# A change to a kernel

A Trainium2 kernel in raw Bass. Each change is traced through the code before it is run; then its result is given, and at the end why.

## The inputs

From the reference program:

~~~python
kernel_name = 'mk_conv_attn_hybrid_d2_conv_nhwc256_r4_748602'
~~~

The reference program's inputs, by name, type and shape:

~~~text
x: float32 [8, 16, 16, 64]
L0_conv_om_kernel: float32 [3, 3, 64, 27]
L0_conv_om_bias: float32 [27]
L0_conv_kernel: float32 [576, 64]
L0_conv_bias: float32 [1, 1, 1, 64]
L1_attn_ln_gamma: float32 [64]
L1_attn_ln_beta: float32 [64]
L1_attn_f_in_proj_w: float32 [256, 64]
L1_attn_f_conv_w: float32 [128, 1, 4]
L1_attn_f_conv_b: float32 [128]
L1_attn_f_x_proj_w: float32 [48, 128]
L1_attn_f_dt_proj_w: float32 [128, 16]
L1_attn_f_dt_proj_b: float32 [128]
L1_attn_f_A_log: float32 [128, 16]
L1_attn_f_D: float32 [128]
L1_attn_f_out_proj_w: float32 [64, 128]
L1_attn_b_in_proj_w: float32 [256, 64]
L1_attn_b_conv_w: float32 [128, 1, 4]
L1_attn_b_conv_b: float32 [128]
L1_attn_b_x_proj_w: float32 [48, 128]
L1_attn_b_dt_proj_w: float32 [128, 16]
L1_attn_b_dt_proj_b: float32 [128]
L1_attn_b_A_log: float32 [128, 16]
L1_attn_b_D: float32 [128]
L1_attn_b_out_proj_w: float32 [64, 128]
L1_ffn_W_gat: float32 [64, 16]
L1_ffn_att_src: float32 [4, 4]
L1_ffn_att_dst: float32 [4, 4]
L1_ffn_b_gat: float32 [16]
L1_ffn_ln_gamma: float32 [16]
L1_ffn_ln_beta: float32 [16]
L1_ffn_W1: float32 [4, 64, 128]
L1_ffn_b1: float32 [4, 128]
L1_ffn_W2: float32 [4, 128, 64]
L1_ffn_b2: float32 [4, 64]
L1_ffn_edge_index: int32 [2, 262144]
~~~

## The kernel

This version passes the check below. Parts that the changes do not touch are left out, as marked.

~~~python
from contextlib import ExitStack
import concourse.bass as bass
from concourse import mybir
P = 128
BATCH, HEIGHT, WIDTH, C = 8, 16, 16, 64
SEQ = HEIGHT * WIDTH
T = BATCH * SEQ
NT = T // P
K2 = 9
OM = 3 * K2
OMW = 32
DI, DS, DTR, TAPS = 128, 16, 16, 4
SEQP = SEQ + 2 * (TAPS - 1)
HALF = T // 2
# ... lines 15 to 28 left out
CAP = 56
# ... lines 30 to 32 left out
TPQ = NT // OMQ
DVE_TAPS = [5, 4] + [3] * (NT - 2)
NPO = T // P
# ... lines 36 to 42 left out
HEADS, EXP = 4, 4
HE = HEADS * EXP
ROW = HE + HEADS
# ... lines 46 to 57 stand in the diff
F32 = mybir.dt.float32
BF16 = mybir.dt.bfloat16
I32 = mybir.dt.int32
# ... lines 61 to 74 left out
def program(nc, a, out):
    with ExitStack() as ctx:
        def sb(name, shape, dt=F32):
            return ctx.enter_context(nc.sbuf_tensor(name, shape, dt))
        def sem(name):
            return ctx.enter_context(nc.semaphore(name))
        ps = ctx.enter_context(nc.psum_tensor("ps", [P, 8, 512], F32))
        def banks(lo, n, parts=P):
            return ps[0:parts, lo:lo + n, :].rearrange("p b n -> p (b n)")
        class Arena:
            def __init__(self, name, words):
                self.mem, self.words, self.top = sb(name, [P, words]), words, 0
            def __call__(self, n, dt=F32, parts=P):
                lo, words = self.top, n if dt != BF16 else (n + 1) // 2
# ... lines 89 to 92 left out
        ident = sb("ident", [P, P])
# ... lines 94 to 103 left out
        sel = sb("sel", [96, 32], BF16)
# ... lines 105 to 118 left out
        neg_a = [sb(f"neg_a{d}", [P, DS]) for d in range(2)]
        diag_d = [sb(f"diag_d{d}", [P, P]) for d in range(2)]
        o_w = [sb(f"o_w{d}", [P, FOLD]) for d in range(2)]
# ... lines 122 to 148 left out
        slot = sb("slot", [P, CAP])
# ... lines 150 to 176 left out
        fold = hr_words[:, 0:2 * FOLD]
# ... lines 178 to 190 left out
        ar = Arena("arena", 26800)
# ... lines 192 to 198 left out
        ar.top = 0
# ... lines 200 to 206 left out
        ar.top = 0
# ... lines 208 to 210 left out
        ar.top = 0
# ... lines 212 to 216 left out
        assert ar.top <= (HI + LO) * HCH // 2
        ar.top = wy_end
        cw_b = [ar(TAPS * DI).rearrange("p (k c) -> p k c", k=TAPS) for _ in range(2)]
        om_t = s_t[1].rearrange("p n q -> p (n q)")[:, 0:TPQ * P]
        ar.top = 0
        xnt = ar(BATCH * SEQP).rearrange("p (b s) -> p b s", b=BATCH)
        x0_at = ar.top
        xs, zs, dtv, uu = ([ar(T)] for _ in range(4))
        bc3 = [ar(T, BF16) for _ in range(2)]
        wg_t = xs[0][0:HE, 0:2 * C]
        loop_at = ar.top
        da = [ar(HALF) for _ in range(2)]
        hh = [ar(HALF) for _ in range(2)]
        gg = [ar(HALF) for _ in range(2)]
        x1_at = ar.top
        for x in (xs, zs, dtv, uu):
            x.append(ar(T))
        ar.top = loop_at
# ... lines 235 to 240 stand in the diff
        hid = [ar(HID * 8) for _ in range(2)]
        assert ar.top <= x0_at + 2 * T
        ar.top = x0_at + 2 * T
        a_e, b_e = (ar(HEADS * NPO * W).rearrange("p (h j w) -> p h j w", h=HEADS, j=NPO) for _ in range(2))
        eo = ar(NPO // 2 * EXP * C).rearrange("p (j e c) -> p j e c", j=NPO // 2, e=EXP)
        assert ar.top <= x1_at
        diff_t = b_e.rearrange("p h j w -> p (h j w)")[:, 0:T // 2]
        left_p = b_e.rearrange("p h j w -> p (h j w)")[:, 0:EXP * NPO * LW].rearrange("p (x j w) -> p x j w", x=EXP, j=NPO)
        ar.top = x1_at
        left_w = ar(HEADS * NPO * LW).rearrange("p (h j w) -> p h j w", h=HEADS, j=NPO)
        assert ar.top <= x1_at + T
# ... lines 252 to 254 left out
        def chunk_exp(wc):
            return banks(2, 2)[:, 0:HEADS * NPO * wc].rearrange("p (h j w) -> p h j w", h=HEADS, j=NPO)
# ... lines 257 to 260 left out
        ar.top = x1_at + T
        prod = ar(HE * NPO * WC_MAX)
        ar.top = x1_at + 2 * T
# ... lines 264 to 268 left out
        br = Arena("arena2", 10528)
        xpad = br(BATCH * (HEIGHT + 2) * (WIDTH + 2)).rearrange("p (b y x) -> p b y x", b=BATCH, x=WIDTH + 2)
        xc = br(T, parts=C).rearrange("p (b q) -> p b q", b=BATCH)
        wx = br(NT * K2 * WIDTH).rearrange("p (t k x) -> p t k x", t=NT, k=K2)
        xn2 = wx.rearrange("p t k x -> p (t k x)")[:, 0:NT * 2 * C].rearrange("p (t r c) -> p t r c", t=NT, r=2)
        s2_at = br.top
        s_buf.append(br(K2 * SEQ).rearrange("p (k y x) -> p k y x", k=K2, x=WIDTH))
        s_rows = [b.rearrange("p k y x -> p k (y x)") for b in s_buf]
        br.top = 0
        own_end = CAP * P // 2
        br.top = s2_at - 512
        sp_ln.append(br(T))
        sp_c.append(br(T))
        assert br.top <= br.words
        br.top = 0
        cs = [br(HALF) for _ in range(2)]
        bx = br(HALF)
        assert br.top <= own_end
        br.top = 0
        b2_rest = br(EXP * C, parts=64)
        b2_part = br(EXP * C, BF16, parts=96)
        br.top = own_end
# ... lines 291 to 301 stand in the diff
            ompad_ready omt_psum omt_ready om_ready om_read off_ready abs_step wx_ready
            hat_ready s_ready s2_ready st_psum st_ready xk_psum xk_ready conv_out t1_ready
            onehot_ready onehot_used hist_ready hist_out hist_back
            ln_var ln_std res_ready res_out res_back xn_ready xn2_ready xnt_psum xnt_ready taps_ready
# ... lines 306 to 312 stand in the diff
        s = {n: sem(n) for n in names}
        block = ctx.enter_context(nc.Block())
        PRE = ("f_", "b_")
        edge_v = a["edges"].rearrange("r (p e) -> r p e", p=P)
        @block.sync
        def _(sp):
# ... lines 319 to 325 left out
            sp.dma_start(b_om[:], a["om_bias"].to_broadcast([P, OM])).then_inc(s["wconv_in"], 16)
            sp.dma_start(w_cv[:], a["kernel"].rearrange("(k c) n -> c k n", c=C)).then_inc(s["wconv_in"], 16)
            sp.dma_start(b_cv[:], a["bias"].to_broadcast([P, C])).then_inc(s["wconv_in"], 16)
# ... lines 329 to 331 left out
            for d, pre in enumerate(PRE):
                sp.dma_start(cw_b[d], a[pre + "conv_w"].to_broadcast([P, TAPS * DI])
# ... lines 334 to 336 left out
            for d, pre in enumerate(PRE):
                sp.dma_start(vec[d][:], a[pre + "vec"]).then_inc(s["wmamba_in"], 16)
                sp.dma_start(xd_w[d][:], a[pre + "xd_w"]).then_inc(s["wmamba_in"], 16)
                for r in range(3):
                    sp.dma_start(xp_w[d][:, 32 * r:32 * r + 32], a[pre + "xp_w"][:, DTR:DTR + 2 * DS]).then_inc(s["wmamba_in"], 16)
                sp.dma_start(dp_w[d][:], a[pre + "dp_w"]).then_inc(s["wmamba_in"], 16)
                sp.dma_start(neg_a[d][:], a[pre + "a_log"]).then_inc(s["wmamba_in"], 16)
                sp.dma_start(o_w[d][:, 0:C], a[pre + "o_w"]).then_inc(s["wmamba_in"], 16)
# ... lines 345 to 351 left out
            sp.dma_start(b2[:], a["b2"].to_broadcast([96, EXP * C])).then_inc(s["wffn_in"], 16)
            sp.dma_start(att[:].rearrange("p a n -> p (a n)"), a["att"].to_broadcast([P, 2 * HE])).then_inc(s["att_in"], 16)
            sp.dma_start(rows16[:].rearrange("p a n -> p (a n)"), a["rows16"].to_broadcast([P, 3 * HE])).then_inc(s["att_in"], 16)
# ... lines 355 to 361 left out
            sp.wait_ge(s["xn_ready"], NT // TPQ)
            sp.dma_start(resb, res_d.rearrange("(p j) c -> p j c", p=P)).then_inc(s["res_back"], 16)
            sp.wait_ge(s["hist_ready"], 1)
# ... lines 365 to 370 stand in the diff
            sp.dma_start(last[:], tab_d[LAST:T, :].to_broadcast([P, ROW])).then_inc(s["last_in"], 16)
            out_v = out.rearrange("(p j) c -> p j c", p=P)
            sp.wait_ge(s["late_ready"], 1)
            sp.dma_start(out_v[:, NPO // 2:NPO], t2[:, NPO // 2:NPO]).then_inc(s["out_done"], 16)
            sp.wait_ge(s["out2_ready"], 1)
            sp.dma_start(out_v[:, 0:POOL_NODES], t2[:, 0:POOL_NODES]).then_inc(s["out_done"], 16)
            sp.wait_ge(s["out_ready"], 1)
            sp.dma_start(out_v[:, POOL_NODES:NPO // 2], t2[:, POOL_NODES:NPO // 2]).then_inc(s["out_done"], 16)
            sp.wait_ge(s["out_done"], 48)
        @block.gpsimd
        def _(g):
            k = Link(g, s["pool_step"])
            k(g.memset(ident[:], 0.0))
            k(g.affine_select(out=ident[:], in_=ident[:], compare_op=ALU.not_equal, fill=1.0, base=0,
                              pattern=[[-1, P]], channel_multiplier=1))
            g.sem_inc(s["ident_ready"], 1)
# ... lines 387 to 420 left out
            def tap_weights(d):
                for r in range(2):
                    rr, tap = slice(C * r, C * r + C), (r if d == 0 else 1 - r)
                    g.tensor_tensor(w_tap[d][rr], in_w[d][rr, 0:DI].unsqueeze(1).to_broadcast([C, TAPS // 2, DI]), cw_b[d][rr, tap:TAPS:2, :],
# ... lines 425 to 428 left out
            g.tensor_tensor(x_tok[:], x_tok[:], b_cv[:].unsqueeze(1).to_broadcast([P, NT, C]), ALU.add).then_inc(s["xb_ready"], 1)
            for i in range(NT):
# ... lines 431 to 434 left out
                kk, nk = slice(DVE_TAPS[i], K2), K2 - DVE_TAPS[i]
                g.tensor_tensor(s_buf[i % 2][:, kk], wy[:, i, kk].unsqueeze(3).to_broadcast([P, nk, HEIGHT, WIDTH]),
                                wx[:, i, kk].unsqueeze(2).to_broadcast([P, nk, HEIGHT, WIDTH]), ALU.mult).then_inc(s["s2_ready"], 1)
# ... lines 438 to 441 left out
                elif i == 5:
                    tap_weights(1)
                elif i == 7:
                    g.wait_ge(s["wmamba_in"], WMAMBA)
# ... lines 446 to 477 stand in the diff
            with g.If(rounds > 0):
                g.wait_ge(s["tab_out"], 16)
                with g.Fori(0, rounds) as r:
                    with g.Fori(0, 8) as c:
# ... lines 482 to 485 left out
                        g.indirect_dma_start(out=left_row[:, 0:ROW], out_offset=None, in_=tab_d,
                                             in_offset=bass.IndirectOffsetOnAxis(ap=left_idx[:, 0:1], axis=0)).then_inc(s["left_row_in"], 16)
# ... lines 488 to 494 left out
                        g.dma_start(left_all.rearrange("p e r -> p (e r)"), left_d.to_broadcast([P, P * (ROW + 1)])).then_inc(s["left_in"], 16)
# ... lines 496 to 498 left out
            for w in range(W):
                g.indirect_dma_start(out=nb[:, w, :], out_offset=None, in_=tab_d,
                                     in_offset=bass.IndirectOffsetOnAxis(ap=src_idx[:, w:w + 1], axis=0)).then_inc(s[f"nb_in{sum(w >= x for x in W_AT[1:])}"], 16)
# ... lines 502 to 508 left out
            g.tensor_tensor(t2[:, jj], t2[:, jj], eo[:, jj, 1, :], ALU.add).then_inc(s["out2_ready"], 1)
        @block.tensor
        def _(pe):
# ... lines 512 to 572 left out
            def hist_chunk(ch):
                pe.wait_ge(s["onehot_ready"], ch + 1)
                for e in range(0, CHUNKS[ch][1], 4):
                    for q in range(4):
                        m = pe.matmul(ps[32 * q:32 * q + 32, 4, 0:LO], one_hi[:, :, e + q], one_lo[:, :, e + q],
                                      start=(ch == 0 and e == 0), stop=(ch == len(CHUNKS) - 1 and e == CHUNKS[ch][1] - 4),
                                      tile_position=(0, 32 * q))
# ... lines 580 to 590 left out
            for i in range(NT):
# ... lines 592 to 611 left out
                elif i == NT - 1:
                    pe.wait_ge(s["fold_ready"], 5)
                    for d in range(2):
                        pe.matmul(ps[:, 7, 256 + 32 * d:256 + 32 * d + ROW], o_wt[d], fold[0:C, C:FOLD], start=True, stop=True).then_inc(s["fold_psum"], 1)
# ... lines 616 to 630 left out
            pe.wait_ge(s["ell_read"], 1)
            pe.transpose(ps[0:1, 4, 3 * P:4 * P], nleft[:, 0:1], ident[:]).then_inc(s["left_psum"], 1)
# ... lines 633 to 664 left out
            def project_z(d):
                for hf in range(2):
# ... lines 667 to 671 left out
                    for q in (2 * hf, 2 * hf + 1):
                        m = pe.matmul(ps[:, 4 * d + q, :], in_w[d][0:C, DI:2 * DI], xnt[0:C, 2 * q:2 * q + 2, TAPS - 1:TAPS - 1 + SEQ],
                                      start=True, stop=True)
                    m.then_inc(s["z_psum"], 1)
            def project_bc_dt(d):
                for hf in range(2):
# ... lines 678 to 681 left out
                    else:
                        pe.wait_ge(s["rest_t_ready"], 1)
# ... lines 684 to 691 left out
            pe.wait_ge(s["dtw_ready"], 2)
            project_bc_dt(0)
            project_x(1)
# ... lines 695 to 781 stand in the diff
                if jp % 4 == 0:
                    pe.wait_ge(s["v_ready"], 8 + 8 * (jp // 4))
                m = pe.transpose(ps[:, 6 + jp // 4, (jp % 4) * P:(jp % 4) * P + P], v_tok[:, 2 * jp:2 * jp + 2, :].rearrange("p j c -> p (j c)"), ident[:])
                if jp % 4 == 3:
                    m.then_inc(s["vt_psum"], 1)
            def expert_bias(h):
                if h:
                    pe.wait_ge(s["eo_read"], 2)
                for bank in (0, 1, 4, 5):
                    pe.matmul(ps[:, bank, :], sel[:, 0:1].to_broadcast([96, P]), b2_part.unsqueeze(1).to_broadcast([96, 2, EXP * C]),
                              start=True, stop=True)
            def expert_out(n):
# ... lines 794 to 797 left out
                for jl in range(8):
                    o = 256 * (jl % 2) + C * e
                    at = 512 * (jl % 2) + P * (jl // 2)
                    m = pe.matmul(ps[:, 4 * (jl // 4) + (jl % 4) // 2, o:o + C], hid[n % 2][:, at:at + P], w2[:, e, :],
                                  start=False, stop=True, skip_group_check=True)
# ... lines 803 to 818 left out
        def _(act):
# ... lines 820 to 825 left out
            for b in range(BATCH):
                f(xpad[C:P, b, 1:1 + HEIGHT, 0:WIDTH], ps[C:P, b // 2, (b % 2) * SEQ:(b % 2) * SEQ + SEQ].rearrange("p (y x) -> p y x", x=WIDTH),
                  ACT.Identity, scale=gnv[C:P, 1, b:b + 1], bias=gnv[C:P, 2, b:b + 1]).then_inc(s["xhat2_ready"], 1)
            act.wait_ge(s["xhat_ready"], BATCH)
            f(xc.rearrange("p b (y x) -> p b y x", x=WIDTH), xpad[0:C, :, 1:1 + HEIGHT, 1:1 + WIDTH], ACT.Copy).then_inc(s["xc_ready"], 1)
            f(pause[:, 3:4], ident[:, 0:1], ACT.Sigmoid)
            act.wait_ge(s["omt_psum"], 1)
            f(om_t, ps[:, 4, :], ACT.Copy).then_inc(s["omt_ready"], 1)
# ... lines 834 to 843 left out
            def xk_copy(n):
# ... lines 845 to 848 left out
                f(xk[b % 2][:, tau, 288 * hf:288 * hf + 288], ps[:, 7, 0:288], ACT.Copy).then_inc(s["xk_ready"], 1)
# ... lines 850 to 857 left out
            for i in range(NT):
                if i >= 2:
                    act.wait_ge(s["conv_out"], i - 1)
                for q in range(3):
                    n = 3 * i + q
                    act.wait_ge(s["st_psum"], n + 1)
                    f(s_t[i % 2][:, 6 * q:6 * q + 6, :].rearrange("p n q -> p (n q)"), banks(2 * (n % 2), 2)[:, 0:6 * P], ACT.Copy).then_inc(s["st_ready"], 1)
# ... lines 865 to 868 left out
                if i == NT - 2:
                    act.wait_ge(s["fold_psum"], 2)
                    f(wg_t, ps[0:HE, 7, 0:2 * C], ACT.Copy).then_inc(s["fold_ready"], 1)
                    for r in range(2):
                        rr, at = slice(C * r, C * r + C), FOLD * r + C
                        f(fold[rr, at:at + HE], ps[rr, 7, 192:192 + HE], ACT.Copy).then_inc(s["fold_ready"], 1)
# ... lines 875 to 878 left out
                if i == NT - 2:
                    act.wait_ge(s["fold_psum"], 3)
                    for r in range(2):
                        rr, at = slice(C * r, C * r + C), FOLD * r + C + HE
                        f(fold[rr, at:at + HEADS], ps[rr, 7, 192 + HE:192 + ROW], ACT.Copy).then_inc(s["fold_ready"], 1)
                elif i == NT - 1:
                    act.wait_ge(s["fold_psum"], 5)
                    for d in range(2):
                        f(o_w[d][:, C:FOLD], ps[:, 7, 256 + 32 * d:256 + 32 * d + ROW], ACT.Copy).then_inc(s["fold_ready"], 1)
# ... lines 888 to 890 left out
            for part in range(2):
# ... lines 892 to 894 left out
                f(xn2[:, sl, 1, :], x_tok[:, sl], ACT.Copy).then_inc(s["xn2_ready"], 1)
# ... lines 896 to 899 left out
            act.wait_ge(s["da_zero"], 1)
            for part in range(2):
                act.wait_ge(s["xnt_psum"], part + 1)
                bb = slice(0, 6) if part == 0 else slice(6, 8)
                for r in range(2):
                    rr = slice(C * r, C * r + C)
                    f(xnt[rr, bb, TAPS - 1 - r:TAPS - 1 - r + SEQ], ps[rr, 3 * part:3 + part, :].rearrange("p b n -> p (b n)").rearrange("p (b s) -> p b s", s=SEQ),
                      ACT.Identity, scale=gb[rr, 0:1], bias=gb[rr, 1:2]).then_inc(s["xnt_ready"], 1)
            act.wait_ge(s["wmamba_in"], WMAMBA)
            for d in range(2):
                f(neg_a[d][:], neg_a[d][:], ACT.Exp).then_inc(s["nega_ready"], 1)
            for d in range(2):
                act.wait_ge(s["nega_ready"], d + 1)
                f(neg_a[d][:], neg_a[d][:], ACT.Copy, scale=-1.0).then_inc(s["nega_ready"], 1)
            for d in range(2):
                act.wait_ge(s["dtw_psum"], 2)
                f(dt_w[d][:], ps[:, 7, DI * d:DI * d + DI], ACT.Copy).then_inc(s["dtw_ready"], 1)
            cols = [slice(HALF * hf, HALF * hf + HALF) for hf in range(2)]
            def silu_z(d):
                for hf in range(2):
                    act.wait_ge(s["z_psum"], 2 * d + hf + 1)
                    f(zs[d][:, cols[hf]], banks(4 * d + 2 * hf, 2), ACT.Silu).then_inc(s["z_ready"], 1)
            for d in range(2):
                for hf in range(2):
                    act.wait_ge(s["xs_psum"], 2 * d + hf + 1)
                    f(xs[d][:, cols[hf]], banks(4 * d + 2 * hf, 2), ACT.Silu, bias=vec[d][:, 0:1]).then_inc(s["xs_ready"], 1)
                    if d == 0 and hf == 0:
                        act.wait_ge(s["look_read"], 1)
                        act.wait_ge(s["rest_t_psum"], 1)
                        f(res_t.rearrange("p a q -> p (a q)"), banks(4, 2), ACT.Copy).then_inc(s["rest_t_ready"], 1)
                for hf in range(2):
                    act.wait_ge(s["dbc_psum"], 2 * d + hf + 1)
                    f(bc3[d][0:96, cols[hf]], banks(4 - 4 * d + 2 * hf, 2, 96), ACT.Copy).then_inc(s["hi_ready"], 1)
                for hf in range(2):
                    act.wait_ge(s["dt_psum"], 2 * d + hf + 1)
                    if d == 0:
                        f(dtv[d][:, cols[hf]], banks(2 * hf, 2), ACT.Relu, bias=vec[d][:, 1:2]).then_inc(s["sp_relu"], 1)
                    f(uu[d][:, cols[hf]], banks(4 * d + 2 * hf, 2), ACT.Abs, bias=vec[d][:, 1:2]).then_inc(s["sp_abs"], 1)
                act.wait_ge(s["sp_abs"], 2 * d + 2)
                f(uu[d], uu[d], ACT.Exp, scale=-1.0).then_inc(s["sp_exp"], 1)
                act.wait_ge(s["sp_exp"], d + 1)
# ... lines 941 to 973 stand in the diff
            for q in range(2):
                act.wait_ge(s["vt_psum"], q + 1)
                f(vt[:, 512 * q:512 * q + 512], ps[:, 6 + q, :], ACT.Copy).then_inc(s["vt_ready"], 1)
            def hidden(n):
# ... lines 978 to 981 left out
                f(hid[n % 2], banks(6, 2), ACT.Gelu, bias=b1[:, e:e + 1]).then_inc(s["hid_ready"], 1)
                if e == 0 and h:
                    experts_read()
            def experts_read():
                act.wait_ge(s["eo_psum"], EXP)
                for hf in range(2):
                    j0 = 4 * hf
                    f(eo[:, j0:j0 + 4].rearrange("p j e c -> p (j e c)"), banks(4 * hf, 2), ACT.Copy).then_inc(s["eo_read"], 1)
# ... lines 990 to 992 left out
            f(g1[:], g1[:], ACT.Exp).then_inc(s["exp_ready"], 1)
            f(g2[:], g2[:], ACT.Exp).then_inc(s["exp_ready"], 1)
            rounds = act.value_load(nleft_i[0:1, 0:1], min_val=0, max_val=EPP)
            with act.If(rounds > 0):
                with act.Fori(0, rounds) as r:
                    with act.Fori(0, 8 * (P // LW)) as c:
                        n = r * (8 * (P // LW)) + c
                        act.wait_ge(s["left_e"], n + 1)
                        f(g1[:], g1[:], ACT.Exp).then_inc(s["left_exp"], 1)
                        f(left_w, left_w, ACT.Exp).then_inc(s["left_exp"], 1)
            for n in range(EARLY, MIDDLE):
                hidden(n)
            for c in range(WCH):
                act.wait_ge(s["e_in"], c + 2)
                f(g1[:], g1[:], ACT.Exp).then_inc(s["exp_ready"], 1)
                e_w = chunk_weights(W_AT[c + 1] - W_AT[c])
                f(chunk_exp(W_AT[c + 1] - W_AT[c]), e_w, ACT.Exp).then_inc(s["exp_ready"], 1)
# ... lines 1010 to 1014 left out
            f(gate[:], gate[:], ACT.Exp).then_inc(s["ln_std"], 1)
        @block.vector
        def _(v):
            k = Link(v, s["dve_step"])
            def bc(ap, axis, n):
                shape = list(ap.unsqueeze(axis).shape)
# ... lines 1021 to 1027 stand in the diff
            v.memset(pause[:], 0.0)
            for b in range(BATCH):
                if b % 2 == 0:
                    v.wait_ge(s["xt_ready"], b // 2 + 1)
                k.go(v.bn_stats(out=st6[:, b, :], in_=ps[:, b // 2, (b % 2) * SEQ:(b % 2) * SEQ + SEQ]))
# ... lines 1033 to 1074 left out
            def read_om():
                v.wait_ge(s["om_ready"], 1)
                tt(om[:].rearrange("p (q i) n -> p i q n", q=OMQ), ps[:, 5, :].rearrange("p (i q n) -> p i q n", i=TPQ, q=OMQ)[:, :, :, 0:OM],
                   b_om[:].unsqueeze(1).unsqueeze(1).to_broadcast([P, TPQ, OMQ, OM]), ALU.add).then_inc(s["om_read"], 1)
# ... lines 1079 to 1113 left out
            def norm(dst, src, diff, sq, st, n, width, out_sem):
# ... lines 1115 to 1127 left out
            def spread(g, src):
                half = slice(TPQ * (g % 2), TPQ * (g % 2) + TPQ)
# ... lines 1130 to 1206 left out
                v.sem_inc(s["look_read"], 1)
# ... lines 1208 to 1216 left out
            def slot_list():
                v.wait_ge(s["ell_psum"], 1)
                v.tensor_copy(ell[:].rearrange("p h w -> p (h w)"), ps[:, 4, 2 * P:2 * P + 2 * W]).then_inc(s["ell_read"], 1)
                v.wait_ge(s["ell_read"], 1)
# ... lines 1221 to 1300 left out
            for r in range(2):
                rr = slice(C * r, C * r + C)
                k(v.memset(xnt[rr, :, 0:TAPS - 1 - r], 0.0))
                m = v.memset(xnt[rr, :, TAPS - 1 - r + SEQ:SEQP], 0.0)
                if r:
                    m.then_inc(s["da_zero"], 1)
# ... lines 1307 to 1313 left out
            ln_end(3)
            left_rounds()
            def rests(d):
# ... lines 1317 to 1322 stand in the diff
            def softplus_low(d):
                v.wait_ge(s["sp_exp"], d + 1)
                k(ts(sp_c[d], uu[d], 1.0, 1.0, ALU.add, ALU.subtract))
                k(tt(sp_c[d], uu[d], sp_c[d], ALU.subtract))
            def softplus_sum(d):
# ... lines 1328 to 1330 left out
                tt(dtv[d], dtv[d], sp_c[d], ALU.add).then_inc(s["dt_ready"], 1)
# ... lines 1332 to 1334 left out
            v.wait_ge(s["bc_ready"], 1)
            rests(1)
            for hf in range(2):
                cols = slice(HALF * hf, HALF * hf + HALF)
                v.wait_ge(s["sp_abs"], 2 + hf + 1)
                ts(dtv[1][:, cols], banks(4 + 2 * hf, 2), vec[1][:, 1:2], 0.0, ALU.add, ALU.max).then_inc(s["sp_relu"], 1)
            softplus_low(1)
            softplus_sum(1)
            def no_decay(d):
# ... lines 1344 to 1359 stand in the diff
                o, x0, x1 = hh[e], da[e], b
                if d:
                    o, x0, x1 = o[:, ::-1], x0[:, ::-1], x1[:, ::-1]
                v.tensor_tensor_scan(o, x0, x1, 0.0, ALU.mult, ALU.add).then_inc(s["scan_ready"], 1)
            def gated(blk):
                d, c0 = blk // 2, (blk % 2) * HALF
                v.wait_ge(s["g_used"], 16 * blk + 18)
                tt(zs[d][:, c0:c0 + HALF], zs[d][:, c0:c0 + HALF], banks(4, 2), ALU.mult).then_inc(s["yg_ready"], 1)
# ... lines 1368 to 1387 stand in the diff
            k(tt(b2_rest, b2[0:64, :], b2_part[0:64, :], ALU.subtract))
            k(v.tensor_copy(b2_part[0:64, :], b2_rest))
            tt(b2_part[0:32, :], b2_rest[0:32, :], b2_part[0:32, :], ALU.subtract).then_inc(s["b2_ready"], 1)
            def tokens(grp):
                j0, j1, bank = J_BANK[grp]
                return ps[:, bank, 0:FOLD * (j1 - j0)].rearrange("p (j n) -> p j n", n=FOLD)
            for grp, (j0, j1, bank) in enumerate(J_BANK):
                v.wait_ge(s["t2_psum"], grp + 1)
                for j in range(j0, j1):
                    v.bn_stats(out=st16[:, j, :], in_=tokens(grp)[:, j - j0, 0:C]).then_inc(s["stats2"], 1)
                v.wait_ge(s["stats2"], j1)
                for j in range(j0, j1):
# ... lines 1400 to 1404 left out
            for grp, (j0, j1, bank) in enumerate(J_BANK):
                tt(hrow[:, j0:j1, :], tokens(grp)[:, :, C:FOLD], bc(lns[:, 5, j0:j1], 2, ROW), ALU.mult).then_inc(s["h_ready"], 1)
            for grp, (j0, j1, bank) in enumerate(J_BANK):
                for j in range(j0, j1):
                    ts(v_tok[:, j, :], tokens(grp)[:, j - j0, 0:C], mv16[:, j, 0:1], lns[:, 5, j:j + 1], ALU.subtract, ALU.mult).then_inc(s["v_ready"], 1)
            for grp, (j0, j1, bank) in enumerate(J_BANK):
                v.tensor_copy(t2[:, j0:j1, :], tokens(grp)[:, :, 0:C]).then_inc(s["t2_ready"], 1)
# ... lines 1412 to 1449 left out
            def left_edges(n, c, at):
                done = [0]
                def step(ins):
                    done[0] += 1
                    ins.then_inc(s["left_step"], 1)
                    v.wait_ge(s["left_step"], at + done[0])
# ... lines 1456 to 1493 left out
            with v.If(rounds > 0):
                with v.Fori(0, rounds) as r:
# ... lines 1496 to 1502 left out
                    with v.Fori(0, 8) as c:
                        at = r * LEFT_ROUND + c * LEFT_COLUMN + 4
# ... lines 1505 to 1557 left out
            for a in range(2):
                j0 = NPO // 2 + 4 * a
# ... lines 1560 to 1617 left out
~~~

## The check

Each version is built for the chip and then run in the instruction-level simulator with its race detector on. The run must end, and the outputs must be finite and agree with the reference within bounds. A version can fail by a data race, a semaphore race, a deadlock, NaN or inf, wrong values, a read of memory that it has not written, or a refusal by the build. The simulator fills memory that was never written with NaN and refuses most reads of bytes that still belong to an earlier tile. The race detector takes semaphore waits and drains, with what follows from them, as order. Queue order serves between TensorE's matmuls and transposes, except in the row-tile case below; on another engine it does not order a compute instruction's write after an earlier compute instruction's read, whatever the distance. It also counts as data races, when nothing orders them, two engines on one PSUM bank and 32-partition quadrant, reads included; two matmuls from different row tiles of one tiling mode into one bank and quadrant; and two Pool instructions in which different Q7 cores both read or both write the same 16 partitions, the cores being counted from each operand's start partition. A wait on an engine's compute instruction covers its earlier compute instructions. Most reads of SBUF or PSUM bytes last written under another tensor's name are refused, padding included.

## Change 1, to the kernel above

~~~diff
--- before.py
+++ after.py
@@ -46,12 +46,13 @@
 FOLD = C + ROW
 JB = 6
 J_BANK = ((0, 6, 2), (6, 12, 3), (12, 16, 0))
+J_GROUP = [0] * 6 + [1] * 6 + [2] * 4
 WMAMBA = 2 * 8 * 16
 HID = 2 * C
 LW = 32
 BIG = 1.0e30
 GROUP = 4
-SLOTS = GROUP + 1
+STATES = 4 * DS
 XK_STREAM, LN_STREAM, COPY_STREAM, Z_STREAM, STATS_STREAM = (24, 20), 26, 10, 12, 14
 LEFT_COLUMN = 9 + (P // LW) * 33
 LEFT_ROUND = 4 + 8 * LEFT_COLUMN
@@ -235,6 +236,7 @@
         sp_ln = [ar(T)]
         sp_c = [ar(T)]
         r1 = ar(T, parts=64)
+        state_rows = ar.mem[C:C + 2 * DS, ar.top - T:ar.top]
         ar.top = 0
         vt = ar(T // 2)
         v_tok, d_tok = (ar(NT * C).rearrange("p (t c) -> p t c", t=NT) for _ in range(2))
@@ -291,11 +293,14 @@
         resb = br(NPO * C).rearrange("p (j c) -> p j c", j=NPO)
         nb = br(W * ROW).rearrange("p (w r) -> p w r", w=W)
         res_t = nb.rearrange("p w r -> p (w r)")[:, 0:NPO // 2 * P].rearrange("p (a q) -> p a q", q=P)
-        t2 = br(NPO * C).rearrange("p (j c) -> p j c", j=NPO)
+        cs.append(br(NPO * C))
+        t2 = cs[2].rearrange("p (j c) -> p j c", j=NPO)
+        cs.append(sb("cs3", [P, HALF])[:])
         nb_t = br(ROW * WC_MAX)
         res_d = nc.dram_tensor("res_scratch", [T, C], F32).ap()
         tab_d = nc.dram_tensor("node_rows", [T, ROW], F32).ap()
         cnt_d = nc.dram_tensor("hist_scratch", [4, T], F32).ap()
+        row_d = nc.dram_tensor("state_rows", [2, 2 * DS, T], F32).ap()
         left_d = nc.dram_tensor("left_scratch", [1, P * (ROW + 1)], F32).ap()
         names = """x_in xb_ready edge_in wconv_in gb_in wmamba_in cw_in wffn_in att_in pool_step xdup_in ident_ready const_ready dve_step act_step
             xt_ready stats_ready pair_ready var_ready std_ready gn_ready xhat_ready xhat2_ready xc_ready
@@ -306,7 +311,7 @@
             xs_psum xs_ready z_psum z_ready dbc_psum hi_ready rest_ready mid_ready bc_ready dt_psum
             dtw_psum dtw_ready sp_relu sp_abs sp_exp sp_ln dt_ready uu_ready nega_ready diag_ready
             own_ready base_psum base_read pay_ready ell_psum idx_ready left_psum left_count left_known
-            ell_read look_read b_psum b_made c_psum bx_ready bx_put da_ready scan_ready c_ready g_ready g_used da_zero yg_ready
+            ell_read look_read rows_kept rows_out c_in0 c_in1 c_in2 c_in3 bx_in b_psum b_made bx_ready bx_put da_ready scan_ready g_ready g_used da_zero yg_ready
             fold_in fold_const fold_psum fold_ready rest_t_psum rest_t_ready b2_ready t2_psum stats2 t2_ready v_ready vt_psum vt_ready h_psum h_ready tab_out last_in nb_in0 nb_in1 nb_in2 nb_in3 e_in exp_ready
             hid_psum hid_ready eo_psum eo_read gate_ready
             left_step pause_step left_idx_ready left_row_in left_out left_in left_e left_exp late_ready out_ready out2_ready out_done""".split()
@@ -365,6 +370,32 @@
             sp.dma_start(cnt_d.rearrange("g (h l) -> (g h) l", l=LO), hist_s[:]).then_inc(s["hist_out"], 16)
             sp.wait_ge(s["hist_out"], 16)
             sp.dma_start(cnt4[:], cnt_d.rearrange("g (p j) -> p g j", p=P)).then_inc(s["hist_back"], 16)
+            def row_of(n, i0):
+                d, c0 = n // (2 * DS), (n // DS) % 2 * HALF
+                return row_d[d, i0:i0 + 1, c0:c0 + HALF].to_broadcast([P, HALF])
+            def b_row(grp):
+                if grp:
+                    sp.wait_ge(s["bx_put"], grp)
+                n = GROUP * grp + GROUP - 1
+                sp.dma_start(bx, row_of(n, n % DS)).then_inc(s["bx_in"], 16)
+            def c_row(n):
+                if n >= GROUP:
+                    sp.wait_ge(s["g_ready"], n - GROUP + 3)
+                sp.dma_start(cs[n % GROUP], row_of(n, DS + n % DS)).then_inc(s[f"c_in{n % GROUP}"], 16)
+            for d in range(2):
+                sp.wait_ge(s["rows_kept"], 2 * d + 2)
+                sp.dma_start(row_d[d], state_rows).then_inc(s["rows_out"], 16)
+                sp.wait_ge(s["rows_out"], 16 * d + 16)
+                if d == 0:
+                    b_row(0)
+                    for n in (0, 1, 3):
+                        c_row(n)
+            sp.wait_ge(s["dt_ready"], 2)
+            c_row(2)
+            for n in range(GROUP, STATES):
+                c_row(n)
+                if n % GROUP == 0:
+                    b_row(n // GROUP)
             sp.wait_ge(s["h_ready"], 3)
             sp.dma_start(tab_d.rearrange("(p j) r -> p j r", p=P), hrow[:]).then_inc(s["tab_out"], 16)
             sp.wait_ge(s["tab_out"], 16)
@@ -446,32 +477,30 @@
                     for d in range(2):
                         g.tensor_tensor(diag_d[d][:], ident[:], vec[d][:, 2:3].to_broadcast([P, P]), ALU.mult).then_inc(s["diag_ready"], 1)
                         g.wait_ge(s["diag_ready"], d + 1)
+            def own_b(grp):
+                d, c0 = grp // (2 * GROUP), grp // GROUP % 2 * HALF
+                g.wait_ge(s["bx_in"], 16 * grp + 16)
+                g.tensor_tensor(bx, uu[d][:, c0:c0 + HALF], bx, ALU.mult).then_inc(s["bx_ready"], 1)
+            def with_c(n):
+                g.wait_ge(s["scan_ready"], n + 3)
+                g.wait_ge(s[f"c_in{n % GROUP}"], 16 * (n // GROUP) + 16)
+                g.wait_ge(s["g_used"], n + 1)
+                g.tensor_tensor(gg[n % 2], hh[n % 2], cs[n % GROUP], ALU.mult).then_inc(s["g_ready"], 1)
             for d in range(2):
                 g.wait_ge(s["mid_ready"], d + 1)
                 g.tensor_tensor(bc3[d][0:32, :], r1[0:32, :], bc3[d][0:32, :], ALU.subtract).then_inc(s["bc_ready"], 1)
                 g.wait_ge(s["dt_ready"], d + 1)
                 g.tensor_tensor(uu[d], dtv[d], xs[d], ALU.mult).then_inc(s["uu_ready"], 1)
+                if d == 0:
+                    g.wait_ge(s["uu_ready"], 1)
+                    own_b(0)
             g.wait_ge(s["bc_ready"], 2)
             g.wait_ge(s["uu_ready"], 2)
-            def own_b(grp, blk):
-                d, c0 = blk // 2, (blk % 2) * HALF
-                g.wait_ge(s["c_ready"], grp * SLOTS + 2)
-                g.tensor_tensor(bx, uu[d][:, c0:c0 + HALF], bx, ALU.mult).then_inc(s["bx_ready"], 1)
-            def with_c(grp):
-                for r in range(GROUP):
-                    n = grp * GROUP + r
-                    g.wait_ge(s["scan_ready"], n + 3)
-                    g.wait_ge(s["c_ready"], grp * SLOTS + (r + 3))
-                    g.wait_ge(s["g_used"], n + 1)
-                    g.tensor_tensor(gg[r % 2], hh[r % 2], cs[r % 2], ALU.mult).then_inc(s["g_ready"], 1)
-            own_b(0, 0)
-            for blk in range(4):
-                with g.Fori(0, DS // GROUP - 1) as it:
-                    with_c(it + 4 * blk)
-                    own_b(it + (4 * blk + 1), blk)
-                with_c(4 * blk + 3)
-                if blk < 3:
-                    own_b(4 * blk + 4, blk + 1)
+            g.wait_ge(s["rows_out"], 32)
+            for n in range(STATES - 1):
+                with_c(n)
+                if n % GROUP == GROUP - 1:
+                    own_b(n // GROUP + 1)
             g.sem_inc(s["pause_step"], 1)
             g.wait_ge(s["left_known"], 1)
             rounds = g.value_load(nleft_i[0:1, 0:1], min_val=0, max_val=EPP)
@@ -695,87 +724,79 @@
             project_bc_dt(1)
             project_z(0)
             project_z(1)
-            def rows(d, hf, i0, n, e):
+            def rows(n):
+                d, hf = n // (2 * DS), n // DS % 2
                 pe.wait_ge(s["scan_ready"], n + 1)
                 for q in range(2):
-                    m = pe.matmul(ps[:, 6 * e + q, :], sel[:, i0].to_broadcast([96, P]),
+                    m = pe.matmul(ps[:, 6 * (n % 2) + q, :], sel[:, n % DS:n % DS + 1].to_broadcast([96, P]),
                                   bc3[d][0:96, hf * HALF + 512 * q:hf * HALF + 512 * q + 512], start=True, stop=True)
                 m.then_inc(s["b_psum"], 1)
-            def rows_c(d, hf, i0, slot):
-                pe.wait_ge(s["c_ready"], slot + 1)
-                for q in range(2):
-                    m = pe.matmul(ps[:, 2 + q, :], sel[:, i0].to_broadcast([96, P]),
-                                  bc3[d][0:96, hf * HALF + 512 * q:hf * HALF + 512 * q + 512], start=True, stop=True)
-                m.then_inc(s["c_psum"], 1)
-            def add_state(n, e):
+            def add_state(n):
                 pe.wait_ge(s["g_ready"], n + 3)
                 for q in range(2):
-                    m = pe.matmul(ps[:, 4 + q, :], ident[:], gg[e][:, 512 * q:512 * q + 512], start=False, stop=True, skip_group_check=True)
+                    m = pe.matmul(ps[:, 4 + q, :], ident[:], gg[n % 2][:, 512 * q:512 * q + 512], start=False, stop=True, skip_group_check=True)
                 m.then_inc(s["g_used"], 1)
             def skip_path(blk):
                 d, c0 = blk // 2, (blk % 2) * HALF
                 for q in range(2):
                     pe.matmul(ps[:, 4 + q, :], diag_d[d][:], xs[d][:, c0 + 512 * q:c0 + 512 * q + 512], start=True, stop=True)
-            def first_rows(blk):
-                d, hf = blk // 2, blk % 2
-                pe.wait_ge(s["bc_ready"], d + 1)
-                rows_c(d, hf, slice(GROUP - 1, GROUP), 4 * blk * SLOTS)
-                for e in range(2):
-                    rows(d, hf, slice(e, e + 1), 16 * blk + e, e)
-                    if e == 0 and blk == 0:
-                        skip_path(0)
-                    rows_c(d, hf, slice(DS + e, DS + e + 1), 4 * blk * SLOTS + 1 + e)
+            def token_out(j, parts=slice(0, P)):
+                j0, j1, bank = J_BANK[J_GROUP[j]]
+                return ps[parts, bank, FOLD * (j - j0):FOLD * (j - j0) + FOLD]
+            def out_rest(j):
+                j0, j1, bank = J_BANK[J_GROUP[j]]
+                pe.matmul(ps[:, bank, FOLD * (j - j0):FOLD * (j - j0) + 2 * FOLD], res_t[:, j // 2, :], fold, start=(j == j0), stop=True,
+                          skip_group_check=True)
+            def out_forward(j):
+                pe.matmul(token_out(j), zs[0][:, j:T:NPO], o_w[0][:], start=False, stop=True, skip_group_check=True)
+            def out_backward(j, half):
+                at = slice(C * half, C * half + C)
+                return pe.matmul(token_out(j, at), zs[1][:, HALF * half + j:HALF * half + HALF:NPO], o_w[1][:], start=False, stop=True,
+                                 tile_position=(0, C * half), skip_group_check=True)
+            early = J_BANK[2][0]
+            pe.wait_ge(s["bc_ready"], 1)
+            pe.wait_ge(s["z_ready"], 1)
+            rows(0)
             pe.wait_ge(s["z_ready"], 3)
             stream(Z_STREAM, 4)
             pe.wait_ge(s["z_ready"], 4)
             pe.wait_ge(s["rest_ready"], 4)
             pe.wait_ge(s["diag_ready"], 2)
-            first_rows(0)
-            for blk in range(4):
-                d, hf = blk // 2, blk % 2
-                rows(d, hf, slice(2, 3), 16 * blk + 2, 0)
-                rows_c(d, hf, slice(DS + 2, DS + 3), 4 * blk * SLOTS + 3)
-                rows_c(d, hf, slice(DS + 3, DS + 4), 4 * blk * SLOTS + 4)
-                if blk:
+            pe.wait_ge(s["rest_t_ready"], 1)
+            for n in range(STATES):
+                blk, i = n // DS, n % DS
+                if n == 2 * DS:
+                    pe.wait_ge(s["bc_ready"], 2)
+                if n and n % GROUP < GROUP - 1:
+                    rows(n)
+                if n == 1:
+                    skip_path(0)
+                elif i == 3 and blk:
                     pe.wait_ge(s["yg_ready"], blk)
                     skip_path(blk)
-                for e in range(2):
-                    add_state(16 * blk + e, e)
-                with pe.Fori(0, DS // GROUP - 1) as it:
-                    n, slot = it * GROUP + 16 * blk, it * SLOTS + (4 * blk + 1) * SLOTS
-                    rows_c(d, hf, bass.ds(it * GROUP + 7, 1), slot)
-                    for r in range(GROUP):
-                        if r < GROUP - 1:
-                            rows(d, hf, bass.ds(it * GROUP + (4 + r), 1), n + (4 + r), r % 2)
-                        rows_c(d, hf, bass.ds(it * GROUP + (DS + 4 + r), 1), slot + (1 + r))
-                        add_state(n + (2 + r), r % 2)
-                if blk < 3:
-                    first_rows(blk + 1)
-                    for e in range(2):
-                        add_state(16 * blk + DS - 2 + e, e)
-            def token_out(grp, j):
-                j0, j1, bank = J_BANK[grp]
-                return ps[:, bank, FOLD * (j - j0):FOLD * (j - j0) + FOLD]
-            def out_first(grp):
-                j0, j1, bank = J_BANK[grp]
-                for j in range(j0, j1, 2):
-                    pe.matmul(ps[:, bank, FOLD * (j - j0):FOLD * (j - j0) + 2 * FOLD], res_t[:, j // 2, :], fold, start=(j == j0), stop=True,
-                              skip_group_check=True)
-                for j in range(j0, j1):
-                    pe.matmul(token_out(grp, j), zs[0][:, j:T:NPO], o_w[0][:], start=False, stop=True, skip_group_check=True)
-            pe.wait_ge(s["rest_t_ready"], 1)
-            pe.wait_ge(s["yg_ready"], 2)
-            pe.wait_ge(s["c_ready"], 4 * DS // GROUP * SLOTS + 1)
-            out_first(0)
-            add_state(4 * DS - 2, 0)
-            out_first(1)
-            add_state(4 * DS - 1, 1)
-            pe.wait_ge(s["scan_ready"], 4 * DS + 1)
-            out_first(2)
+                if n >= 3:
+                    add_state(n - 3)
+                if blk == 2 and i >= 4:
+                    j = i - 4
+                    if j % 2 == 0:
+                        out_rest(j)
+                    out_forward(j)
+                elif blk == 3 and i >= 4:
+                    out_backward(i - 4, 0)
+            add_state(STATES - 3)
+            pe.wait_ge(s["scan_ready"], STATES + 1)
+            for j in range(early, NPO):
+                if j % 2 == 0:
+                    out_rest(j)
+                out_forward(j)
+            add_state(STATES - 2)
+            add_state(STATES - 1)
+            for j in range(early, NPO):
+                out_backward(j, 0)
             pe.wait_ge(s["yg_ready"], 4)
             for grp in range(3):
                 for j in range(J_BANK[grp][0], J_BANK[grp][1]):
-                    m = pe.matmul(token_out(grp, j), zs[1][:, j:T:NPO], o_w[1][:], start=False, stop=True, skip_group_check=True)
+                    m = out_backward(j, 1)
                 m.then_inc(s["t2_psum"], 1)
             stream(STATS_STREAM, 6)
             for jp in range(NPO // 2):
@@ -941,33 +962,19 @@
                 f(sp_ln[d], uu[d], ACT.Ln, bias=1.0).then_inc(s["sp_ln"], 1)
             silu_z(0)
             silu_z(1)
-            def b_copy(grp):
-                act.wait_ge(s["c_psum"], grp * SLOTS + 1)
-                f(bx, banks(2, 2), ACT.Copy).then_inc(s["c_ready"], 1)
-            def states(grp, src, lo, d, column):
-                for r in range(GROUP):
-                    n, e = grp * GROUP + r, r % 2
-                    act.wait_ge(s["scan_ready"], n + 1)
-                    f(da[e].rearrange("p (b s) -> p b s", s=SEQ)[:, :, lo:lo + SEQ - 1], src, ACT.Exp,
-                      scale=neg_a[d][:, column(r)]).then_inc(s["da_ready"], 1)
-                    if r == 0:
-                        b_copy(grp)
-                    if r == GROUP - 1:
-                        act.wait_ge(s["bx_ready"], grp + 1)
-                        f(banks(6, 2), bx, ACT.Copy).then_inc(s["bx_put"], 1)
-                    act.wait_ge(s["c_psum"], grp * SLOTS + (r + 2))
-                    act.wait_ge(s["g_ready"], n + 1)
-                    f(cs[e], banks(2, 2), ACT.Copy).then_inc(s["c_ready"], 1)
             act.wait_ge(s["nega_ready"], 4)
-            for d in range(2):
-                act.wait_ge(s["dt_ready"], d + 1)
-                act.wait_ge(s["da_zero"], 2 + d)
-                lo = 1 - d
-                for hf in range(2):
-                    blk, c0 = 2 * d + hf, hf * HALF
-                    src = dtv[d][:, c0:c0 + HALF].rearrange("p (b s) -> p b s", s=SEQ)[:, :, lo:lo + SEQ - 1]
-                    with act.Fori(0, DS // GROUP) as it:
-                        states(it + 4 * blk, src, lo, d, lambda r: bass.ds(it * GROUP + r, 1))
+            for n in range(STATES):
+                d, c0, lo = n // (2 * DS), n // DS % 2 * HALF, 1 - n // (2 * DS)
+                if n % (2 * DS) == 0:
+                    act.wait_ge(s["dt_ready"], d + 1)
+                    act.wait_ge(s["da_zero"], 2 + d)
+                act.wait_ge(s["scan_ready"], n + 1)
+                f(da[n % 2].rearrange("p (b s) -> p b s", s=SEQ)[:, :, lo:lo + SEQ - 1],
+                  dtv[d][:, c0:c0 + HALF].rearrange("p (b s) -> p b s", s=SEQ)[:, :, lo:lo + SEQ - 1], ACT.Exp,
+                  scale=neg_a[d][:, n % DS:n % DS + 1]).then_inc(s["da_ready"], 1)
+                if n % GROUP == GROUP - 1:
+                    act.wait_ge(s["bx_ready"], n // GROUP + 1)
+                    f(banks(6, 2), bx, ACT.Copy).then_inc(s["bx_put"], 1)
             f(pause[:, 3:4], ident[:, 0:1], ACT.Sqrt)
             act.wait_ge(s["ln_var"], 9)
             f(lns[:, 4, :], lns[:, 3, :], ACT.Sqrt).then_inc(s["ln_std"], 1)
@@ -1021,7 +1028,6 @@
                 shape[axis] = n
                 return ap.unsqueeze(axis).to_broadcast(shape)
             tt, ts, stt = v.tensor_tensor, v.tensor_scalar, v.scalar_tensor_tensor
-            v.sem_inc(s["c_ready"], 1)
             v.sem_inc(s["g_ready"], 2)
             v.sem_inc(s["g_used"], 2)
             v.sem_inc(s["scan_ready"], 2)
@@ -1317,6 +1323,9 @@
                 for hf in range(2):
                     cols = slice(HALF * hf, HALF * hf + HALF)
                     v.wait_ge(s["hi_ready"], 2 * d + hf + 1)
+                    if d and hf == 0:
+                        v.wait_ge(s["rows_out"], 16)
+                    v.tensor_copy(state_rows[:, cols], ps[C:C + 2 * DS, 4 - 4 * d + 2 * hf:6 - 4 * d + 2 * hf, :].rearrange("p b n -> p (b n)")).then_inc(s["rows_kept"], 1)
                     tt(r1[:, cols], banks(4 - 4 * d + 2 * hf, 2, 64), bc3[d][0:64, cols], ALU.subtract).then_inc(s["rest_ready"], 1)
                 v.wait_ge(s["rest_ready"], 2 * d + 2)
                 v.tensor_copy(bc3[d][0:64, :], r1).then_inc(s["mid_ready"], 1)
@@ -1344,16 +1353,16 @@
                 first = 0 if d == 0 else SEQ - 1
                 k(v.memset(da[0].rearrange("p (b s) -> p b s", s=SEQ)[:, :, first:first + 1], 0.0))
                 v.memset(da[1].rearrange("p (b s) -> p b s", s=SEQ)[:, :, first:first + 1], 0.0).then_inc(s["da_zero"], 1)
-            def scan_state(blk, grp, r):
-                d, c0, n, e = blk // 2, (blk % 2) * HALF, grp * GROUP + r, r % 2
+            def scan_state(n):
+                d, c0, grp, e = n // (2 * DS), n // DS % 2 * HALF, n // GROUP, n % 2
                 b = banks(6 * e, 2)
-                if r < GROUP - 1:
-                    made = grp * (GROUP - 1) + (r + 1)
+                if n % GROUP < GROUP - 1:
+                    made = grp * (GROUP - 1) + n % GROUP + 1
                     v.wait_ge(s["b_psum"], made)
                     tt(b, uu[d][:, c0:c0 + HALF], b, ALU.mult).then_inc(s["b_made"], 1)
                 v.wait_ge(s["da_ready"], n + 1)
                 v.wait_ge(s["g_ready"], n + 1)
-                if r < GROUP - 1:
+                if n % GROUP < GROUP - 1:
                     v.wait_ge(s["b_made"], made)
                 else:
                     v.wait_ge(s["bx_put"], grp + 1)
@@ -1368,20 +1377,18 @@
             v.wait_ge(s["dt_ready"], 2)
             v.wait_ge(s["uu_ready"], 1)
             no_decay(0)
-            for blk in range(4):
-                if blk == 2:
+            for n in range(STATES):
+                if n == 2 * DS:
                     v.wait_ge(s["uu_ready"], 2)
-                    v.wait_ge(s["scan_ready"], 34)
+                    v.wait_ge(s["scan_ready"], n + 2)
                     no_decay(1)
-                for r in range(2):
-                    scan_state(blk, 4 * blk, r)
-                if blk:
-                    gated(blk - 1)
-                for r in range(2, GROUP):
-                    scan_state(blk, 4 * blk, r)
-                with v.Fori(0, DS // GROUP - 1) as it:
-                    for r in range(GROUP):
-                        scan_state(blk, it + (4 * blk + 1), r)
+                scan_state(n)
+                if n % DS == 1 and n > DS:
+                    gated(n // DS - 1)
+            v.wait_ge(s["scan_ready"], STATES + 2)
+            v.wait_ge(s["c_in3"], 16 * (STATES // GROUP))
+            v.wait_ge(s["g_used"], STATES)
+            tt(gg[1], hh[1], cs[GROUP - 1], ALU.mult).then_inc(s["g_ready"], 1)
             gated(3)
             v.wait_ge(s["wffn_in"], 96)
             k(v.tensor_copy(b2_part, b2[:]))
~~~

### Trace

1. The hunks in diff order.
 - Constants: `J_GROUP`; `STATES` = 64 replaces `SLOTS`.
 - `state_rows`: partitions 64..95 of `r1`'s columns.
 - `cs` grows to four: `cs[2]` is `t2`'s words, `cs[3]` is a new 4 KiB tensor. `row_d` in DRAM is new.
 - Semaphores: `c_psum` and `c_ready` go; `rows_kept rows_out c_in0..3 bx_in` come.
 - SP: stores the rows, then broadcasts B rows to `bx` and C rows to `cs`.
 - Pool: unrolled `with_c(0..62)` and `own_b`; waits `rows_out` 32.
 - PE: `rows`, `add_state`, and output matmuls spread over blocks 2 and 3 (banks 2, 3, 0); backward ones split in halves.
 - ACT: loses the `bx` and `cs` copies.
 - DVE: `state_rows` copies, unrolled scans, and the last `gg[1]` product with `g_ready` +1.

2. `state_rows`: does it alias something live? After `ar.top = loop_at` come `sp_ln`, `sp_c`, `r1`, each T words. `da`, `hh`, `gg` fill the same 3T, so `r1`'s columns are `gg[0]` and `gg[1]`. Pool writes `gg` only after `g.wait_ge(s["rows_out"], 32)`, when both stores have read the rows. DVE's overwrite for d=1 waits `rows_out` 16. SP stores after `rows_kept` 2d+2, and each d adds 2. Closed.

3. Contents: `xp_w` has three copies of B and C, 32 columns each, so PSUM partitions 64..95 hold B in rows 0..15 and C in rows 16..31. Start partition 64, fp32 and a VectorE read of PSUM are legal. The copy waits `hi_ready`, after ACT's reader of that bank pair, and stands before the `tt` that increments `rest_ready`, so a wait on the latter covers it. `row_of(n, DS + n % DS)` is C and `row_of(n, n % DS)` with n = 3, 7, ... is B. For n=35: d=1, c0=0, B row 3. Correct.

4. First writes of `cs[0]`, `cs[1]`, `bx` by DMA: arena2 words 0..3071, held before by `xpad` and the start of `xc`, and below the bound `own_end`, 3584. SP issues them after `rows_kept` 2, which DVE gives after `slot_list`'s printed `ell_psum` wait. The matmuls that read `xpad` and `xc` are left out; the printed order on DVE supports the reuse. `cs[2]` may cross `sp_ln[1]` (6432..8479); its first DMA follows `sp.wait_ge(s["dt_ready"], 2)`, after the DVE sum that reads it. At the other end, the `t2` copies wait `t2_psum`, which follows all `add_state` calls.

5. Slot reuse: `c_row(n)` waits `g_ready` n-1. With the initial 2 that is products 0..n-4, so the reader of slot n%4 is done and its DMA had been awaited. For n=4: 3 = 2+1. For n=63: 62 = 2+60, product 59. Each `c_in` semaphore has one DMA in flight. Correct up to here.

6. `bx`: `b_row(grp)` waits `bx_put` grp, ACT's read of the preceding group. `own_b(grp)` waits 16·grp+16. Could SP's order close a cycle? For grp=1: `c_row(4)` needs product 0. `b_row(1)` needs `bx_put` 1, which needs `bx_ready` 1 (given inside the d=0 pass) and `scan_ready` 4 (scan 1). None needs `c_row(5)`. The middle trip grp=8 has the same distances: `bx_put` 8 needs `own_b(7)`, issued after product 27. `rests(1)` waits `rows_out` 16, whose store needs only `rests(0)`. No cycle.

7. PSUM for the states: even n uses banks 0,1 and odd n banks 6,7. `rows(n)` waits `scan_ready` n+1, i.e. scan n-2. `rows(0)` follows `z_ready` 1 (banks 0,1 read out); `rows(1)` and `skip_path(0)` follow `z_ready` 4. `skip_path(blk)` at i=3 follows `add_state(16blk-1)` at i=2 and the `yg_ready` wait. DVE's `gated(0)` at n=17 waits `g_used` 18 = 2+16; PE reaches `add_state(15)` at n=18 after `rows(18)`, which needs `scan_ready` 19, scan 16, already past. No deadlock.

8. Output matmuls: `out_forward` starts at n=36, after `yg_ready` 2 at n=35; `out_backward(j, 0)` starts at n=52, after `yg_ready` 3 at n=51, and reads only the first half of `zs[1]`. `start=(j == j0)` clears bits only on the first pair of each bank; the later pairs find clear bits and overwrite, as the Trainium skill's PSUM page describes. Forward and backward parts then add. Tiles (0,0) and (0,64) share row tile 0. Banks 2,3 are free since `z_ready` 4. Bank 0 is taken after `scan_ready` 65, scan 62, its last reader. Correct.

9. The end. Pool's loop is `range(STATES - 1)`, so it gives products 0..62, each `g_ready` +1. Product 63 is on DVE: waits `scan_ready` 66, `c_in3` 256, `g_used` 64, then `tt(gg[1], hh[1], cs[GROUP - 1], ALU.mult).then_inc(s["g_ready"], 1)`. `c_in3` gets 16 DMAs × 16 = 256, reachable. `g_used` 64 = 2+62, `add_state` 0..61, so `gg[1]` from product 61 was consumed. The data side of `gg[1]` is ordered.

10. Does any of these waits order product 62 before DVE's increment? `scan_state(63)` waits `g_ready` 64 = 2+62, products 0..61. `c_row(63)` needed only product 59. `bx_put` 16 needs `own_b(15)`, which Pool issues after product 59, before 62. `add_state(61)` waits 64, again products 0..61. Product 62 on Pool waits `scan_ready` 65, `c_in2` and `g_used` 63, so it may run beside scan 63 and DVE's product. No line orders it first.

11. Effect on PE: `add_state(STATES - 2)` waits `g_ready` 65. It can be met by 2 + products 0..62, or by 2 + products 0..61 + DVE's product 63. In the second case PE reads `gg[0]` while Pool may still be writing it. The wait can be met by different increments on two engines. Durations: the GPSIMD page has about 4.5 µs for a 2048-element fp32 add, so about half for 1024. DVE has a scan plus a product of about 1.1 µs each after product 61. The finishes are close, and durations are no order for the detector anyway. The value 66 for `add_state(63)` needs all.

12. Other double-source semaphores: DVE's initial `v.sem_inc(s["g_ready"], 2)` precedes any scan, and so every Pool product. `bx_in` and `rows_out` have one DMA outstanding each. `gated(3)` waits 66, all additions. `b2_rest` in `cs[0]` follows it. The cross-engine hand-over of `g_ready` at 65 is the only open count.

13. Weighing: rows, slots, banks and arithmetic hold. The remaining fault is structural, present on every schedule: DVE's last `g_ready` increment is unordered with Pool's for product 62 while PE waits for 65. The attached data race on `gg[0]` follows only from that ambiguous wait. Forecast: a semaphore race is reported.

Verdict before the run: it fails with a semaphore race (chance of passing: 6 in 100).

### Result

The version failed with a semaphore race.

~~~text
SemaphoreRace: PE (I-3018) waits for semaphore $200 g_ready >= 65, which can be met by Pool (I-700) (incremented it to 65) and also by DVE (I-4875) (incremented it to 66): on hardware the wait may pass after either.
~~~

## Trying a fix

Steps 10 and 11 found this fault: PE's wait for `g_ready` 65, in `add_state(62)`, can count Pool's product 62 or DVE's product 63. A repair must order DVE's increment after Pool's; a DVE wait for 65, before the product, supplies that and keeps every total.

~~~diff
--- before.py
+++ after.py
@@ -1389,4 +1389,5 @@
             v.wait_ge(s["c_in3"], 16 * (STATES // GROUP))
             v.wait_ge(s["g_used"], STATES)
+            v.wait_ge(s["g_ready"], STATES + 1)
             tt(gg[1], hh[1], cs[GROUP - 1], ALU.mult).then_inc(s["g_ready"], 1)
             gated(3)
~~~

DVE's initial 2 and Pool's 63 products make exactly 65, so DVE's own increment is the 66th and comes after all that `add_state(62)` counts. Product 62 needs scan 62, `c_in2` and `add_state(60)`, none of which needs DVE's product, so no cycle arises. The product's overlap with Pool's last one is given up. The remaining risk is a second fault in the output matmuls or the reused slots, which the first report may have hidden. Chance of passing: 85 in 100.

The patched version passed the check.

The run confirms that a DVE wait for 65 removes the race and closes no cycle; the version was not run on a chip. It cures the fault but adds more order than needed: the product, too, waits for Pool's, losing that overlap. "A repair must order DVE's increment after Pool's" is too strong: DVE's product could raise `scan_ready` to 67 instead, with `add_state(63)` waiting for that, and keep the overlap; by the printed counts this would do, but it was not run.

## Why change 1 failed

The rule is in the message: a wait that increments of two engines can meet, with no order between them, may pass after either. Before the change Pool alone raised `g_ready` after DVE's initial 2, in the order of the states, so each count named its products.

A run on a chip could be harmed. The Trainium skill's architecture page says engines synchronize only through semaphores, so with DVE first PE could add a `gg[0]` that Pool is still writing, giving wrong sums.

The trace in hindsight. Steps 9 to 11 decided it, and their counts hold. Step 11 has one wrong figure, "about 1.1 µs each": the skill's fp32 `tensor_tensor` formula gives (1024 + 151)/0.96 ≈ 1224 ns for the product, and that formula is not one for the scan. The finding did not depend on it. Step 4 rested on left-out lines for the last matmuls that read `xpad` and `xc`. The patched version passes with the aliases, slot reuse and bank schedule of steps 2 to 8 unchanged, which settles those doubts for the check only.

To carry over. When the last item of a counted series moves to another engine but keeps the shared semaphore, check, for every wait below the final value, that its increment is ordered after the increments which that wait counts, or after the wait itself; the wait just below the final value is the first to test.
